# A change to a kernel

A Trainium2 kernel in raw Bass. Each change is traced through the code before it is run; then its result is given, and at the end why.

## The inputs

From the reference program:

~~~python
kernel_name = 'mk_seq_postln_d2_jaxref_r8_4bf7a7'
~~~

The reference program's inputs, by name, type and shape:

~~~text
L0_attn_x: float32 [4, 512, 128]
L0_attn_wq: float32 [1024, 128]
L0_attn_w_kv_down: float32 [64, 128]
L0_attn_w_k_up: float32 [1024, 64]
L0_attn_w_v_up: float32 [1024, 64]
L0_attn_wo: float32 [128, 1024]
L0_ffn_keys: float32 [16, 128]
L0_ffn_w1: float32 [16, 512, 128]
L0_ffn_b1: float32 [16, 512]
L0_ffn_w2: float32 [16, 128, 512]
L0_ffn_b2: float32 [16, 128]
L0_ffn_rw: float32 [16, 128]
L0_ffn_rb: float32 [16]
L1_attn_Wq: float32 [128, 128]
L1_attn_Wk: float32 [128, 128]
L1_attn_Wv: float32 [128, 128]
L1_ffn_wqkv: float32 [2, 128, 1536]
L1_ffn_q_scale: float32 [2, 64]
L1_ffn_k_scale: float32 [2, 64]
L1_ffn_wo: float32 [2, 512, 128]
L1_ffn_ln_g: float32 [2, 128]
L1_ffn_ln_b: float32 [2, 128]
L1_ffn_w1: float32 [2, 128, 682]
L1_ffn_b1: float32 [2, 682]
L1_ffn_w2: float32 [2, 341, 128]
L1_ffn_b2: float32 [2, 128]
~~~

## The kernel

This version passes the check below. Parts that the changes do not touch are left out, as marked.

~~~python
from collections import namedtuple
from contextlib import ExitStack
import numpy as np
import concourse.bass as bass
from concourse import mybir
ALU = mybir.AluOpType
ACT = mybir.ActivationFunctionType
AX = mybir.AxisListType
F32 = mybir.dt.float32
BF16 = mybir.dt.bfloat16
F32R = mybir.dt.float32r
I32 = mybir.dt.int32
# ... lines 13 to 86 left out
def wait_past(eng, sem, count):
    if not isinstance(count, int) or count > 0:
        eng.wait_ge(sem, count)
# ... lines 90 to 116 left out
def front(nc, ctx, io, keep, heads, y):
# ... lines 118 to 144 left out
    before = sb("before", [P, P])
# ... lines 146 to 327 left out
                         (before, "before"), (tile_no, "tile_no"), (place, "place"), (expert, "expert"), (segment, "segment")):
# ... lines 329 to 411 left out
    def _(pool):
# ... lines 413 to 424 left out
        def deviation(i, b):
            t = tiles(b)
            r = NB * i + b
            pool.wait_ge(mv_done, r + 1)
            nc.gpsimd.tensor_tensor(var[:, i, t], mv[:, i, t, 1], eps[:, :], ALU.add).then_inc(norm_step, 1)
            nc.gpsimd.tensor_tensor(nmean[:, i, t], mv[:, i, t, 0], neg_one[:, :], ALU.mult).then_inc(norm_step, 1)
            pool.wait_ge(norm_step, 2 * (r + 1))
            nc.gpsimd.tensor_tensor(rstd[:, i, t], var[:, i, t], neg_half[:, :], ALU.pow).then_inc(rstd_done, 1)
            pool.wait_ge(rstd_done, 2 * r + 1)
            nc.gpsimd.tensor_tensor(nbias[:, i, t], nmean[:, i, t], rstd[:, i, t], ALU.mult).then_inc(rstd_done, 1)
# ... lines 435 to 480 left out
        for n in range(NI):
# ... lines 482 to 492 left out
            if b >= 0:
                if h == 1:
                    deviation(0, b)
# ... lines 496 to 501 left out
        deviation(0, LASTB)
        send(LASTB - 1, 11, TPB * TOPK)
        for j in range(NTILE):
# ... lines 505 to 509 left out
            for b in range(LASTB):
                if j == FETCH[b] + 10:
                    deviation(1, b)
        for b in range(NB):
            if FETCH[b] + 10 >= NTILE if b < LASTB else True:
                deviation(1, b)
    @block.scalar
    def _(act):
# ... lines 518 to 538 left out
        def normalise(b, i):
            if i == 0:
                act.wait_ge(rstd_done, 2 * (b + 1))
            t = b * TPB + i
            nc.scalar.activation(x[:, t, :], x[:, t, :], ACT.Identity, scale=rstd[:, 0, t:t + 1],
                                 bias=nbias[:, 0, t:t + 1]).then_inc(norm_done, 1)
# ... lines 545 to 572 left out
        for n in range(NI):
# ... lines 574 to 585 left out
            if b >= 0 and h == 2:
                normalise(b, 0)
# ... lines 588 to 592 left out
            if b >= 0:
                if h == 2:
                    normalise(b, 1)
# ... lines 596 to 604 left out
            if b >= 0 and h == 2:
                normalise(b, 2)
# ... lines 607 to 611 left out
            if b >= 0 and h == 2:
                normalise(b, 3)
        copy_pT(NI - 1, 3)
        copy_o(NI - 1)
        for j in range(NTILE):
            gelus(j)
            if j == 1:
                for i in range(TPB):
                    normalise(LASTB, i)
# ... lines 621 to 624 left out
            if j - 1 in GATE_TILE:
                copy_gates(GATE_TILE.index(j - 1))
# ... lines 627 to 645 left out
    def _(dve):
# ... lines 647 to 677 left out
        def normalise(n):
            dve.wait_ge(r_mm, n + 1)
            dve.wait_ge(o_ev, n + 1)
            wait_past(dve, y_mm, n)
            nc.vector.tensor_tensor(oT[:, :], m_ps, o_sb[:, :], ALU.mult).then_inc(o_norm, 1)
# ... lines 683 to 688 left out
        def moments(i, b):
            if i == 0:
                dve.wait_ge(y_add, NP0 * (b + 1))
            elif b < LASTB:
                dve.wait_ge(sum_step, 3 * (b + 1))
            else:
                dve.wait_ge(sum_done, 1)
            for t in range(TPB):
                src = sum_ps[:, t * P:(t + 1) * P] if i and b == LASTB else x[:, b * TPB + t, :]
                nc.vector.bn_stats(stats[:, i, b * TPB + t, :], src).then_inc(stats_done, 1)
            dve.wait_ge(stats_done, TPB * (NB * i + b + 1))
            for t in range(b * TPB, (b + 1) * TPB):
                ins = nc.vector.bn_aggr(mv[:, i, t, :], stats[:, i, t, :])
            ins.then_inc(mv_done, 1)
# ... lines 703 to 898 left out
        for n in range(NI):
# ... lines 900 to 923 left out
            if n:
                normalise(n - 1)
            rowmax(n, 3, 0)
            rowmax(n, 3, 1)
            if b >= 0:
                if h == 1:
                    moments(0, b)
# ... lines 931 to 956 left out
        normalise(NI - 1)
        add_y(NI - 1)
        copy_xg(1)
        moments(0, LASTB)
        for j in range(NTILE):
# ... lines 962 to 1001 left out
            if j - 4 in GATE_TILE:
                add_b2(GATE_TILE.index(j - 4))
            for b in range(2):
                if 0 <= j - FETCH[b] - 7 < 3:
                    add_parts(b, j - FETCH[b] - 7)
                if j == FETCH[b] + 10:
                    moments(1, b)
# ... lines 1009 to 1015 left out
        moments(1, 2)
# ... lines 1017 to 1019 left out
        moments(1, 3)
# ... lines 1021 to 1024 left out
    def _(pe):
# ... lines 1026 to 1160 left out
        def turn_rows(j):
# ... lines 1162 to 1164 left out
            elif j == 1:
# ... lines 1166 to 1280 left out
        for j in range(NTILE):
# ... lines 1282 to 1292 left out
            if j in GATE_TILE:
                turn_gates(GATE_TILE.index(j))
            if j - 3 in GATE_TILE:
                biases(GATE_TILE.index(j - 3))
# ... lines 1297 to 1371 left out
        if m:
            act.wait_ge(self.st_done, w + 1)
        c = 2 * w * NB
        self.nc.scalar.activation(self.lead[:, w, :], self.product(m, w), ACT.Copy,
                                  scale=self.keep["first"].rot[:, c:c + 1]).then_inc(self.lead_ev, 1)
    def copy_shift(self, act):
        act.wait_ge(self.sh_mm, 1)
        self.nc.scalar.activation(self.shT[:, 0, :], self.shT_ps, ACT.Copy).then_inc(self.sh_ev, 1)
    def remain(self, dve, m, w):
        dve.wait_ge(self.lead_ev, 2 * m + w + 1)
        c = (2 * w + 1) * NB
        self.nc.vector.scalar_tensor_tensor(self.st[:, w, m, :], self.product(m, w), self.keep["first"].rot[:, c:c + 1],
                                            self.lead[:, w, :], ALU.mult, ALU.subtract).then_inc(self.st_done, 1)
    def maxima(self, dve, k):
        g = 2 * (k % 2)
        dve.wait_ge(self.max_mm, 2 * k + 2)
        self.nc.vector.tensor_reduce(self.negmax[:, 0, k // 2, g:g + 2],
                                     self.ps[:, self.bank(k, 0):self.bank(k, 0) + 2, :], AX.X, ALU.max, negate=True
                                     ).then_inc(self.max_done, 2)
    def shift(self, dve):
        dve.wait_ge(self.max_done, 16)
        dve.wait_ge(self.shp_zero, 1)
        self.nc.vector.tensor_copy(self.shp[:, :, :, 0], self.negmax[:, 0, :, :]).then_inc(self.sh_step, 1)
        dve.wait_ge(self.sh_step, 1)
        self.nc.vector.tensor_tensor(self.shp[:, :, :, 1], self.negmax[:, 0, :, :], self.shp[:, :, :, 0], ALU.subtract
                                     ).then_inc(self.sh_step, 1)
def attention1(nc, keep, tiles):
    def sb(name, shape, dt=F32):
        return tiles.tile("c_sb_" + name, shape, dt)
    def sem(name):
        return nc.alloc_semaphore("c_" + name)
    ps = keep["ps"]
    m_ps = ps[:, 7, :]
    o_ps = ps[:, 6, :]
    shT_ps = o_ps.bitcast(BF16)[:, 0:S]
    head = keep["head"]
    lead, st, negmax, shp, shT, oneb = head.lead, head.st, head.negmax, head.shp, head.shT, head.oneb
    qk_mm, lead_ev, st_done = head.qk_mm, head.lead_ev, head.st_done
    max_mm, max_done = head.max_mm, head.max_done
    sh_step, sh_mm, sh_ev = head.sh_step, head.sh_mm, head.sh_ev
    first = keep["first"]
    wq, wk, wv, rot, identb = first.wq, first.wk, first.wv, first.rot, first.identb
    v_all = sb("v_all", [P, NT, P])
    v1 = sb("v1", [P, 2, TPB, 4, 32])
    pT = sb("pT", [P, 2, 4, TPB, S])
    oT = sb("oT", [P, S])
    rcp = sb("rcp", [P, TPB, 4])
    att = sb("att", [P, TPB, 4, HD1])
    n_stats = sb("n_stats", [P, NT, 6])
    n_mv = sb("n_mv", [P, NT, 2])
    n_var = sb("n_var", [P, NT])
    n_rstd = sb("n_rstd", [P, NT])
    eps = sb("eps", [P, TPB])
    neg_half = sb("neg_half", [P, TPB])
    x, xT, xs, ident = keep["x"], keep["xT"], keep["xT_full"], keep["ident"]
    v1_zero = sem("v1_zero")
    v_mm = sem("v_mm")
    v_ev = sem("v_ev")
    e_mm = sem("e_mm")
    exp_done = sem("exp_done")
    v1_done = sem("v1_done")
    pv_mm = sem("pv_mm")
    oT_ev = sem("oT_ev")
    oT_mm = sem("oT_mm")
    rcp_done = sem("rcp_done")
    att_done = sem("att_done")
    x_add = sem("x_add")
    n_const = sem("n_const")
    stats_done = sem("stats_done")
    mv_done = sem("mv_done")
    var_done = sem("var_done")
    rstd_done = sem("rstd_done")
    norm_done = sem("norm_done")
    n_mm = sem("n_mm")
    low_ev = sem("low_ev")
    high_ev = sem("high_ev")
    kept = sem("kept")
    NQ = NB * QUADS
    NUNIT = 8
    ALL = NQ * NUNIT
# ... lines 1452 to 1457 stand in the diff
        return AHEAD + 2 * e if e < ALL - AHEAD else ALL + e
    def pair_no(turn):
        return turn % 3 if turn < 2 * ALL - NUNIT else 1 + (turn + 1) % 2
    def pair(turn):
        return slice(2 * pair_no(turn), 2 * pair_no(turn) + 2)
    FREE = [turn for turn in range(2 * ALL) if pair_no(turn) == 0][-1]
    def wait_bank(pe, turn, i):
        last = turn - 1
        while last >= 0 and pair_no(last) != pair_no(turn):
            last -= 1
        if last < 0:
            return
        if last < AHEAD:
            pe.wait_ge(max_done, 2 * last + i + 1)
        elif last >= 2 * ALL - AHEAD:
            pe.wait_ge(exp_done, 2 * (last - ALL) + i + 1)
        elif (last - AHEAD) % 2 == 0:
            pe.wait_ge(exp_done, last - AHEAD + i + 1)
        else:
            pe.wait_ge(max_done, last - AHEAD - 1 + 2 * AHEAD + i + 1)
    def split(k):
        return k // NUNIT, k % NUNIT // 2, 2 * (k % 2)
    def gpsimd(pool, local):
        nc.gpsimd.memset(v1[:, :, :, :, :], 0.0).then_inc(v1_zero, 1)
        pool.wait_ge(v1_zero, 1)
        nc.gpsimd.memset(v1[:, :, :, :, HD1:HD1 + 1], 1.0).then_inc(v1_zero, 1)
        nc.gpsimd.memset(eps[:, :], EPS).then_inc(n_const, 1)
        nc.gpsimd.memset(neg_half[:, :], -0.5).then_inc(n_const, 1)
        pool.wait_ge(v1_zero, 2)
        pool.wait_ge(n_const, 2)
        def values_in(m):
            b, q = m // QUADS, m % QUADS
            pool.wait_ge(v_ev, b + 1)
            if m >= 2:
                pool.wait_ge(pv_mm, m - 1)
            nc.gpsimd.tensor_copy(v1[:, m % 2, :, :, 0:HD1],
                                  v_all[:, b * TPB:(b + 1) * TPB, q * 32:(q + 1) * 32]
                                  .rearrange("p t (g d) -> p t g d", g=4)).then_inc(v1_done, 1)
        def add(m):
            b, q = m // QUADS, m % QUADS
            pool.wait_ge(att_done, m + 1)
            xs = x[:, b * TPB:(b + 1) * TPB, q * 32:(q + 1) * 32]
            nc.gpsimd.tensor_tensor(xs, xs, att[:, :, :, :].rearrange("p t g d -> p t (g d)"), ALU.add
                                    ).then_inc(x_add, 1)
        def deviation(b):
            t = slice(b * TPB, (b + 1) * TPB)
            pool.wait_ge(mv_done, b + 1)
            nc.gpsimd.tensor_tensor(n_var[:, t], n_mv[:, t, 1], eps[:, :], ALU.add).then_inc(var_done, 1)
            pool.wait_ge(var_done, b + 1)
            nc.gpsimd.tensor_tensor(n_rstd[:, t], n_var[:, t], neg_half[:, :], ALU.pow).then_inc(rstd_done, 1)
        def save(b):
            ts = slice(b * TPB, (b + 1) * TPB)
# ... lines 1510 to 1521 stand in the diff
        for b in range(LAST):
            save(b)
        deviation(LAST)
        save(LAST)
    def scalar(act, local):
        def leading(m, w):
            act.wait_ge(qk_mm, 2 * m + w + 1)
            act.wait_ge(st_done, 2 * m + w - 1)
            c = 2 * w * NB + m // QUADS
            nc.scalar.activation(lead[:, w, :], m_ps, ACT.Copy, scale=rot[:, c:c + 1]).then_inc(lead_ev, 1)
        def copy_v(b):
            act.wait_ge(v_mm, b + 1)
            nc.scalar.activation(v_all[:, b * TPB:(b + 1) * TPB, :].rearrange("p t d -> p (t d)"), o_ps, ACT.Copy
                                 ).then_inc(v_ev, 1)
        def copy_shift(m):
            act.wait_ge(sh_mm, m + 1)
            if m >= 2:
                act.wait_ge(e_mm, 2 * NUNIT * (m - 1))
            nc.scalar.activation(shT[:, m % 2, :], shT_ps, ACT.Copy).then_inc(sh_ev, 1)
        def exps(e):
            m, t, g = split(e)
            if e % NUNIT == 0 and m >= 2:
                act.wait_ge(pv_mm, m - 1)
            for i in range(2):
                act.wait_ge(e_mm, 2 * e + i + 1)
                nc.scalar.activation(pT[:, m % 2, g + i, t, :], ps[:, pair(exp_turn(e)).start + i, :], ACT.Exp,
                                     scale=SCALE).then_inc(exp_done, 1)
        def copy_o(m):
            act.wait_ge(pv_mm, m + 1)
            if m:
                act.wait_ge(oT_mm, m)
            nc.scalar.activation(oT[:, :], o_ps, ACT.Copy).then_inc(oT_ev, 1)
        leading(2, 0)
        for m in range(NQ):
            e = m * NUNIT
            exps(e)
            if m == 0:
                leading(2, 1)
                copy_v(0)
            elif m + 2 < NQ:
                leading(m + 2, 1)
            exps(e + 1)
            if m == 0:
                copy_v(1)
            exps(e + 2)
            if m == 0:
                copy_v(2)
            exps(e + 3)
            if m == 0:
                copy_v(3)
            exps(e + 4)
            if m + 3 < NQ:
                leading(m + 3, 0)
            if m == NQ - 1:
                local.copy_qk(0)
            if m:
                copy_o(m - 1)
            exps(e + 5)
            if m == NQ - 1:
                local.squares(0)
            exps(e + 6)
            if m + 1 < NQ:
                copy_shift(m + 1)
            exps(e + 7)
        local.copy_v(0, 0)
        local.copy_v(1, 1)
        local.copy_qk(1)
        copy_o(NQ - 1)
        local.copy_qT(0, 0)
        local.copy_kT(0, 0)
        local.squares(1)
        def low_half():
            act.wait_ge(n_mm, NB)
            nc.scalar.activation(xs[0:64, LAST, 0:S], m_ps[0:64, :], ACT.Copy).then_inc(low_ev, 1)
        return low_half
    def vector(dve, local, tables):
        def remain(m, w):
            dve.wait_ge(lead_ev, 2 * m + w + 1)
            if m >= 4:
                dve.wait_ge(e_mm, 2 * NUNIT * (m - 3))
            c = (2 * w + 1) * NB + m // QUADS
            nc.vector.scalar_tensor_tensor(st[:, w, m % 4, :], m_ps, rot[:, c:c + 1], lead[:, w, :],
                                           ALU.mult, ALU.subtract).then_inc(st_done, 1)
        def maxima(k):
            m, t, g = split(k)
            if k % NUNIT == 0 and m >= 2:
                dve.wait_ge(sh_step, 2 * (m - 1))
            for i in range(2):
                dve.wait_ge(max_mm, 2 * k + i + 1)
                nc.vector.tensor_reduce(negmax[:, m % 2, t, g + i:g + i + 1], ps[:, pair(max_turn(k)).start + i, :],
                                        AX.X, ALU.max, negate=True).then_inc(max_done, 1)
        def shift_lead(m):
            dve.wait_ge(max_done, 2 * NUNIT * (m + 1))
            dve.wait_ge(sh_mm, m)
            nc.vector.tensor_copy(shp[:, :, :, 0], negmax[:, m % 2, :, :]).then_inc(sh_step, 1)
        def shift_remain(m):
            dve.wait_ge(sh_step, 2 * m + 1)
            nc.vector.tensor_tensor(shp[:, :, :, 1], negmax[:, m % 2, :, :], shp[:, :, :, 0], ALU.subtract
                                    ).then_inc(sh_step, 1)
        def normalise(m):
            dve.wait_ge(oT_mm, m + 1)
            if m:
                dve.wait_ge(x_add, m)
            o4 = m_ps.rearrange("p (t g c) -> p t g c", t=TPB, g=4)
            nc.vector.reciprocal(rcp[:, :, :], o4[:, :, :, HD1]).then_inc(rcp_done, 1)
            dve.wait_ge(rcp_done, m + 1)
            nc.vector.tensor_tensor(att[:, :, :, :], o4[:, :, :, 0:HD1],
                                    rcp[:, :, :, None].broadcast_to([P, TPB, 4, HD1]), ALU.mult
                                    ).then_inc(att_done, 1)
        def moments(b):
            dve.wait_ge(x_add, QUADS * (b + 1))
            for n in range(b * TPB, (b + 1) * TPB):
                nc.vector.bn_stats(n_stats[:, n, :], x[:, n, :]).then_inc(stats_done, 1)
            dve.wait_ge(stats_done, TPB * (b + 1))
            for n in range(b * TPB, (b + 1) * TPB):
                ins = nc.vector.bn_aggr(n_mv[:, n, :], n_stats[:, n, :])
            ins.then_inc(mv_done, 1)
        def standard(b):
            dve.wait_ge(rstd_done, b + 1)
            for n in range(b * TPB, (b + 1) * TPB):
                ins = nc.vector.tensor_scalar(x[:, n, :], x[:, n, :], n_mv[:, n, 0:1], n_rstd[:, n:n + 1],
                                              ALU.subtract, ALU.mult)
            ins.then_inc(norm_done, 1)
        def low_half(b):
            dve.wait_ge(n_mm, b + 1)
            nc.vector.tensor_copy(xs[0:64, b, 0:S], m_ps[0:64, :]).then_inc(low_ev, 1)
        def high_half(b):
            dve.wait_ge(n_mm, b + 1)
            if b == LAST:
                dve.wait_ge(low_ev, NB)
            nc.vector.tensor_copy(xs[64:P, b, 1:S + 1], m_ps[64:P, :]).then_inc(high_ev, 1)
        maxima(8)
        remain(2, 0)
        maxima(9)
        maxima(10)
        for m in range(NQ - 1):
            k = m * NUNIT + AHEAD
            maxima(k)
            if m == 0:
                remain(2, 1)
            maxima(k + 1)
            if m and m + 2 < NQ:
                remain(m + 2, 1)
            if m == 2:
                tables()
            maxima(k + 2)
# ... lines 1668 to 1676 stand in the diff
                remain(m + 3, 0)
# ... lines 1678 to 1698 stand in the diff
        local.rope_c(1, 1)
        return moments, standard, high_half
    def tensor(pe, local):
        def project(m, w):
            b, q = m // QUADS, m % QUADS
            pe.wait_ge(st_done, 2 * m + w)
            if m >= 5 and w == 0:
                pe.wait_ge(att_done, m - 4)
            nc.tensor.matmul(m_ps, (wq, wk)[w][:, q * P:(q + 1) * P], xT[:, b, :],
                             start=True, stop=True).then_inc(qk_mm, 1)
        def project_v(b):
            if b:
                pe.wait_ge(v_ev, b)
            else:
                pe.wait_ge(sh_ev, 1)
            for t in range(TPB):
                ins = nc.tensor.matmul(o_ps[:, t * P:(t + 1) * P], xT[:, b, t * P:(t + 1) * P], wv[:, :],
                                       start=True, stop=True)
            ins.then_inc(v_mm, 1)
        def max_scores(k):
            m, i, g0 = split(k)
            u = max_turn(k)
            if k % NUNIT == 0:
                pe.wait_ge(st_done, 2 * (m + 1))
            for g in (g0, g0 + 1):
                r = slice(32 * g, 32 * g + 32)
                wait_bank(pe, u, g - g0)
                nc.tensor.matmul(ps[:, pair(u).start + g - g0, :], st[r, 0, m % 4, i * P:(i + 1) * P],
                                 st[r, 1, m % 4, :], start=True, stop=True).then_inc(max_mm, 1)
        def exp_scores(e):
            m, t, g0 = split(e)
            u = exp_turn(e)
            if e % NUNIT == 0:
                pe.wait_ge(sh_ev, m + 1)
            for g in (g0, g0 + 1):
                r = slice(32 * g, 32 * g + 32)
                wait_bank(pe, u, g - g0)
                nc.tensor.matmul(ps[:, pair(u).start + g - g0, :], st[r, 1, m % 4, t * P:(t + 1) * P],
                                 st[r, 0, m % 4, :], start=True, stop=False, skip_group_check=True)
            for g in (g0, g0 + 1):
                r = slice(32 * g, 32 * g + 32)
                nc.tensor.matmul(ps[:, pair(u).start + g - g0, :], oneb[r, :], shT[r, m % 2, :],
                                 start=False, stop=True, skip_group_check=True).then_inc(e_mm, 1)
        def turn_shift(m):
            pe.wait_ge(sh_step, 2 * (m + 1))
            if m == 1:
                pe.wait_ge(v_ev, NB)
            else:
                pe.wait_ge(oT_ev, m - 1)
            for i in range(TPB):
                ins = nc.tensor.transpose(shT_ps[:, i * P:(i + 1) * P],
                                          shp[:, i, :, :].rearrange("p g c -> p (g c)"), identb[:, :])
            ins.then_inc(sh_mm, 1)
        def sums(m, t):
            if t == 0:
                pe.wait_ge(v1_done, m + 1)
                pe.wait_ge(sh_ev, min(m + 2, NQ))
                if m:
                    pe.wait_ge(oT_ev, m)
            pe.wait_ge(exp_done, 2 * (NUNIT * m + 2 * (t + 1)))
            for g in range(4):
                ins = nc.tensor.matmul(ps[32 * g:32 * g + 32, 6, :], v1[:, m % 2, t, g, :], pT[:, m % 2, g, t, :],
                                       start=(t == 0), stop=(t == TPB - 1), skip_group_check=True)
            if t == TPB - 1:
                ins.then_inc(pv_mm, 1)
        def turn_o(m):
            pe.wait_ge(oT_ev, m + 1)
# ... lines 1766 to 1775 stand in the diff
        def turn_x(b):
# ... lines 1777 to 1787 stand in the diff
        project(2, 0)
        for k in range(NUNIT, AHEAD):
            max_scores(k)
        for m in range(NQ):
            for r in range(NUNIT):
                e = m * NUNIT + r
                exp_scores(e)
                if e + AHEAD < ALL:
                    max_scores(e + AHEAD)
                if m == 0 and r == 0:
                    project(2, 1)
                if m == 0 and r < NB:
                    project_v(r)
                if m and r < TPB:
                    sums(m - 1, r)
                if r == 2 and m >= 2:
                    turn_o(m - 2)
                if r == 4 and m + 3 < NQ:
                    project(m + 3, 0)
                if r == 6 and m + 1 < NQ:
# ... lines 1808 to 1819 stand in the diff
        local.project_v(1, 1)
        turn_o(NQ - 2)
        sums(NQ - 1, 2)
        sums(NQ - 1, 3)
        local.project_qk(1, 1)
        turn_o(NQ - 1)
        local.turn_qk(0, 0)
        local.turn_qk(0, 1)
        return turn_x
    def first_banks(pe):
        pe.wait_ge(exp_done, 2 * (FREE - ALL + 1))
    def batch_ready(pe, b):
        pe.wait_ge(low_ev, b + 1)
        pe.wait_ge(high_ev, b + 1)
    def score_banks(pe):
        pe.wait_ge(exp_done, 2 * ALL)
    def sum_bank(pe):
        pe.wait_ge(oT_ev, NQ)
    return Ahead(gpsimd, scalar, vector, tensor, first_banks, batch_ready, score_banks, sum_bank)
class Tiles:
    def __init__(self, nc, ctx):
        self.nc, self.ctx, self.known = nc, ctx, {}
    def tile(self, name, shape, dt=F32):
        if name not in self.known:
            self.known[name] = self.ctx.enter_context(self.nc.sbuf_tensor(name, shape, dt))
        return self.known[name]
    def share(self):
        pT, v_all = self.known["c_sb_pT"], self.known["c_sb_v_all"]
        even, odd = (pT[:, k, :, :, :].rearrange("p g t s -> p (g t) s") for k in range(2))
        def flat(half, a, b):
            return half[:, a:b, :].rearrange("p a s -> p (a s)")
        views = dict(qk_raw=even[:, 0:2, :], sqr=flat(even, 2, 4), qk_c=even[:, 4:6, :], qk_s=even[:, 6:8, :],
                     qk_r=even[:, 8:10, :], k_n=even[:, 10, :],
                     qT=flat(even, 11, 13).rearrange("p (w a n) -> p w a n", w=2, a=NH2 // 2),
                     kT=flat(even, 13, 16).rearrange("p (w m a n) -> p w m a n", w=2, m=2, a=3),
                     probT=flat(odd, 0, 2)[:, 0:6 * P].rearrange("p (k n) -> p k n", k=2),
                     rden_x=odd[:, 2, :].rearrange("p (h d) -> p h d", d=HD2), o_sb=odd[:, 3, :],
                     v=v_all[:, :, :].rearrange("p (b t) d -> p b (t d)", b=NB))
        for name, view in views.items():
            self.known["l_sb_" + name] = view
        views = dict(hT=odd[:, 4, :], hn=odd[:, 5, :].rearrange("p (t d) -> p t d", d=D), hnT=odd[:, 6:8, :],
                     gl=odd[:, 8:10, :], hid=odd[:, 10:16, :].rearrange("p (a k) s -> p a k s", a=2))
        for name, view in views.items():
            self.known["g_sb_" + name] = view
Ahead = namedtuple("Ahead", "gpsimd scalar vector tensor first_banks batch_ready score_banks sum_bank")
Local = namedtuple("Local", "tables gpsimd scalar vector tensor qkT_ev exp_done pT_ev o_ev y_add")
LocalPool = namedtuple("LocalPool", "clear start step")
LocalScalar = namedtuple("LocalScalar", "step first last copy_qk squares copy_v copy_qT copy_kT")
LocalVector = namedtuple("LocalVector", "clear step first last rope_c squares rope_sum")
LocalTensor = namedtuple("LocalTensor", "step first last project_qk project_v turn_qk")
Mlp = namedtuple("Mlp", "gpsimd scalar vector tensor first_banks batch_ready score_banks sum_bank f_norm_done")
MlpPool = namedtuple("MlpPool", "clear deviation add_x3 final_deviation")
MlpScalar = namedtuple("MlpScalar", "shift copy_hn batch last")
MlpVector = namedtuple("MlpVector", "moments normalise batch last")
MlpTensor = namedtuple("MlpTensor", "turn_x turn_h turn_hn up batch last")
def local_attention(nc, keep, tiles, layer):
    def head(k, i):
        return 4 * (k // 2) + 2 * i + k % 2
    def keys(t, i):
        if t:
            return slice(i * KEYS, (i + 1) * KEYS)
        return slice(2 * i * P, (2 * i + 1) * P)
    def blocks(t, a):
        a = a.rearrange("p (a n) -> p a n", n=P)
        return a if t else a[:, 0:3:2, :]
    def sb(name, shape):
        return tiles.tile("l_sb_" + name, shape)
    def sem(name):
        return nc.alloc_semaphore(f"l{layer}_" + name)
    ps = keep["ps"]
    o_ps = ps[:, 6, :]
    m_ps = ps[:, 7, :]
    PAIRS = NH2 // 2
    tab_c = sb(f"tab_c{layer}", [P, TPB, 2, HD2])
    tab_s = sb(f"tab_s{layer}", [P, TPB, 2, HD2])
    pre = keep["pre"]
    wqkv, wo, qks = pre.wqkv[layer], pre.wo[layer], pre.qks[layer]
    base_c, base_s, wmask, identb = pre.base_c, pre.base_s, pre.wmask, keep["first"].identb
    qk_raw = sb("qk_raw", [P, 2, INNER])
    sqr = sb("sqr", [P, 2 * INNER])
# ... lines 1900 to 2012 left out
    def scalar(act):
# ... lines 2014 to 2019 left out
        def squares(n):
            act.wait_ge(raw_done, n + 1)
            wait_past(act, ssq_sum, n)
            nc.scalar.activation(sqr[:, :], qk_raw[:, :, :].rearrange("p a n -> p (a n)"), ACT.Square
                                 ).then_inc(sqr_done, 1)
# ... lines 2025 to 2063 left out
        def step(n):
# ... lines 2065 to 2081 left out
            if n + 2 < NT:
                squares(n + 2)
# ... lines 2084 to 2095 left out
        def first(low_half):
# ... lines 2097 to 2103 left out
            low_half()
            copy_pT(0, 0, 3)
            copy_kT(1, 1)
            squares(2)
        return LocalScalar(step, first, last, copy_qk, squares, copy_v, copy_qT, copy_kT)
    def vector(dve):
# ... lines 2110 to 2112 left out
        def rope_c(n, t):
            if n == 0:
                dve.wait_ge(tab_done, 3)
            dve.wait_ge(raw_done, n + 1)
            wait_past(dve, rope_add, n)
            nc.vector.tensor_tensor(qk_c[:, :, :].rearrange("p w (g d) -> p w g d", d=HD2), raw,
                                    tab(tab_c, t, 0, HD2), ALU.mult).then_inc(c_mul, 1)
# ... lines 2120 to 2124 left out
        def squares(n):
            dve.wait_ge(sqr_done, n + 1)
            nc.vector.tensor_reduce(ssq[:, :], sqr[:, :].rearrange("p (g d) -> p g d", d=HD2), AX.X, ALU.add
                                    ).then_inc(ssq_sum, 1)
            dve.wait_ge(ssq_sum, n + 1)
            wait_past(dve, rn_step, 2 * n)
            nc.vector.tensor_scalar(ssqc[:, :], ssq[:, :], 1e-24, None, ALU.max).then_inc(ssq_done, 1)
# ... lines 2132 to 2148 left out
        def normalise(n):
            dve.wait_ge(r_mm, n + 1)
            dve.wait_ge(o_ev, n + 1)
            wait_past(dve, y_mm, n)
            nc.vector.tensor_tensor(oT[:, :], m_ps, o_sb[:, :], ALU.mult).then_inc(o_norm, 1)
# ... lines 2154 to 2156 left out
        def step(n):
# ... lines 2158 to 2160 left out
            if n + 1 < NT:
                squares(n + 1)
# ... lines 2163 to 2167 left out
            if n:
                normalise(n - 1)
            copy_pT(n, t, 2)
            reciprocal(n, t)
            if n + 2 < NT:
                rope_c(n + 2, (t + 2) % TPB)
            if n:
                add_y(n - 1)
        def last(mlp):
# ... lines 2177 to 2182 left out
            normalise(n - 1)
            copy_pT(n, t, 2)
            reciprocal(n, t)
            mlp.moments(0)
            add_y(n - 1)
            mlp.normalise(0)
            normalise(n)
            add_y(n)
        def first(moments, standard, high_half):
            rowmax(0, 0, 0)
            rowmax(0, 0, 1)
            moments(NB - 1)
            squares(1)
            copy_pT(0, 0, 0)
            standard(NB - 1)
# ... lines 2198 to 2200 left out
            high_half(NB - 1)
            copy_pT(0, 0, 2)
            reciprocal(0, 0)
            rope_c(2, 2)
        return LocalVector(clear, step, first, last, rope_c, squares, rope_sum)
    def tensor(pe, ahead):
# ... lines 2207 to 2324 left out
        def last(mlp):
# ... lines 2326 to 2328 left out
            mlp.turn_x(0)
# ... lines 2330 to 2340 left out
            mlp.turn_x(1)
# ... lines 2342 to 2344 left out
        def first(turn_x):
# ... lines 2346 to 2353 left out
            turn_x(NB - 1)
# ... lines 2355 to 2358 left out
def gated_mlp(nc, keep, tiles, layer):
# ... lines 2360 to 2379 left out
    LAST = NB - 1
# ... lines 2381 to 2409 left out
    def y_ps(b, t):
        if b == LAST and not onward:
            return ps[:, (7, 0, 1, 2)[t], 0:P]
        return ps[:, 7, t * P:(t + 1) * P]
    def gpsimd(pool):
# ... lines 2415 to 2420 left out
        def deviation(b):
            t = slice(b * TPB, (b + 1) * TPB)
            pool.wait_ge(mv_done, b + 1)
            nc.gpsimd.tensor_tensor(var[:, t], mv[:, t, 1], eps[:, :], ALU.add).then_inc(var_done, 1)
            pool.wait_ge(var_done, b + 1)
            nc.gpsimd.tensor_tensor(rstd[:, t], var[:, t], neg_half[:, :], ALU.pow).then_inc(rstd_done, 1)
# ... lines 2427 to 2436 left out
        return MlpPool(clear, deviation, add_x3, final_deviation)
    def scalar(act):
# ... lines 2439 to 2466 left out
        def last(local):
            local.copy_qk(0)
            local.squares(0)
            gelu(LAST, 0)
            local.copy_v(0, 0)
            gelu(LAST, 1)
            local.copy_v(1, 1)
            gelu(LAST, 2)
            copy_x2(LAST - 1)
            local.copy_qk(1)
            local.copy_qT(0, 0)
            copy_x2(LAST)
            local.copy_kT(0, 0)
            local.squares(1)
        return MlpScalar(shift, copy_hn, batch, last)
    def vector(dve):
        def moments(b):
            dve.wait_ge(h_mm, b + 1)
            for t in range(TPB):
                nc.vector.bn_stats(stats[:, b * TPB + t, :], ps[:, 1, t * P:(t + 1) * P]).then_inc(stats_done, 1)
            dve.wait_ge(stats_done, TPB * (b + 1))
            for t in range(TPB):
                ins = nc.vector.bn_aggr(mv[:, b * TPB + t, :], stats[:, b * TPB + t, :])
            ins.then_inc(mv_done, 1)
        def normalise(b):
            dve.wait_ge(rstd_done, b + 1)
            if b:
                dve.wait_ge(hn_mm, b)
            for t in range(TPB):
                n = b * TPB + t
                ins = nc.vector.tensor_scalar(hn[:, t, :], ps[:, 1, t * P:(t + 1) * P], mv[:, n, 0:1],
                                              rstd[:, n:n + 1], ALU.subtract, ALU.mult)
            ins.then_inc(hn_done, 1)
# ... lines 2500 to 2517 left out
        def final_moments(b):
            for n in range(b * TPB, (b + 1) * TPB):
                if b == LAST:
                    dve.wait_ge(y_add, n - LAST * TPB + LAST + 1)
# ... lines 2522 to 2534 left out
        def add_tiles():
            dve.wait_ge(x3_add, NB)
            for t in range(TPB):
                n = LAST * TPB + t
                dve.wait_ge(y_mm, LAST + t + 1)
                nc.vector.tensor_tensor(x[:, n, :], y_ps(LAST, t), x[:, n, :], ALU.add
                                        ).then_inc(y_add, 1)
        def batch(b):
# ... lines 2543 to 2545 left out
            if b + 1 < NB:
                moments(b + 1)
            gate(b, 1)
            if b + 1 < NB:
                normalise(b + 1)
# ... lines 2551 to 2553 left out
            if onward or b < LAST:
# ... lines 2555 to 2559 left out
        def last(local):
            local.rope_c(0, 0)
            gate(LAST, 0)
            local.squares(0)
            gate(LAST, 1)
            gate(LAST, 2)
            local.rope_sum(0)
            add(LAST)
            local.rope_c(1, 1)
        return MlpVector(moments, normalise, batch, last)
    def tensor(pe, ahead):
# ... lines 2571 to 2574 left out
        def turn_x(b):
            pe.wait_ge(ahead.y_add, TPB * (b + 1))
            if b:
                pe.wait_ge(x1_ev, 2 * b)
            else:
                pe.wait_ge(ahead.qkT_ev, 3 * NT)
            turn(0, lambda t: x[:, b * TPB + t, :], x1_mm)
# ... lines 2582 to 2614 left out
        def down(b):
# ... lines 2616 to 2622 left out
            for t in range(TPB):
# ... lines 2624 to 2627 left out
                if b == LAST and not onward and t + 1 < TPB:
# ... lines 2629 to 2633 left out
        def batch(b):
            if b and b + 1 < NB:
                turn_x(b + 1)
# ... lines 2637 to 2646 left out
        def last(local):
            local.project_qk(0, 0)
            up(LAST, 0)
            up(LAST, 1)
            local.project_v(0, 0)
            local.project_v(1, 1)
            up(LAST, 2)
            turn_x2(LAST - 1)
            local.project_qk(1, 1)
            down(LAST)
            local.turn_qk(0, 0)
            turn_x2(LAST)
            local.turn_qk(0, 1)
        return MlpTensor(turn_x, turn_h, turn_hn, up, batch, last)
# ... lines 2661 to 2671 left out
def layers(nc, ctx, io, keep, out):
# ... lines 2673 to 2680 left out
    def _(pool):
        local, mlp = [a.gpsimd(pool) for a in locals_], [a.gpsimd(pool) for a in mlps]
# ... lines 2683 to 2688 left out
        mlp[0].deviation(0)
        mlp[0].deviation(1)
        locals_[1].tables(nc.gpsimd)
        mlp[0].deviation(2)
        mlp[0].deviation(3)
# ... lines 2694 to 2696 left out
        mlp[1].deviation(0)
        mlp[1].add_x3(0)
        mlp[1].deviation(1)
        mlp[1].add_x3(1)
        for b in range(1, NB):
            mlp[1].final_deviation(b - 1)
            if b + 1 < NB:
                mlp[1].deviation(b + 1)
# ... lines 2705 to 2708 left out
        local, mlp = [a.scalar(act) for a in locals_], [a.scalar(act) for a in mlps]
# ... lines 2710 to 2723 left out
        local, mlp = [a.vector(dve) for a in locals_], [a.vector(dve) for a in mlps]
# ... lines 2725 to 2739 left out
        local = [locals_[0].tensor(pe, att), locals_[1].tensor(pe, mlps[0])]
# ... lines 2741 to 2879 left out
~~~

## The check

Each version is built for the chip and then run in the instruction-level simulator with its race detector on. The run must end, and the outputs must be finite and agree with the reference within bounds. A version can fail by a data race, a semaphore race, a deadlock, NaN or inf, wrong values, a read of memory that it has not written, or a refusal by the build. The simulator fills memory that was never written with NaN and refuses most reads of bytes that still belong to an earlier tile.

## Change 1, to the kernel above

~~~diff
--- before.py
+++ after.py
@@ -1452,6 +1452,7 @@
     AHEAD = 11
     SCALE = HD1 ** -0.5
     LAST = NB - 1
+    READY = (9, 11, NQ - 2)
     def max_turn(k):
         return k if k < AHEAD else 2 * k - AHEAD + 1
     def exp_turn(e):
@@ -1510,12 +1511,11 @@
             pool.wait_ge(norm_done, b + 1)
             nc.gpsimd.tensor_copy(keep["x3"][:, ts, :], x[:, ts, :]).then_inc(kept, 1)
         for m in range(NQ):
-            if m == NQ - 1:
-                for b in range(LAST):
-                    deviation(b)
             values_in(m)
             if m >= 2:
                 add(m - 2)
+            if m in READY:
+                deviation(READY.index(m))
         local.start()
         add(NQ - 2)
         add(NQ - 1)
@@ -1668,9 +1668,20 @@
             maxima(k + 3)
             if m >= 2:
                 normalise(m - 2)
+            if m in READY:
+                moments(READY.index(m))
             maxima(k + 4)
             shift_lead(m + 1)
             shift_remain(m + 1)
+            if m - 1 in READY:
+                standard(READY.index(m - 1))
+            if m == NQ - 3:
+                low_half(0)
+                high_half(0)
+            if m == NQ - 2:
+                low_half(1)
+                high_half(1)
+                standard(2)
             if m + 2 < NQ:
                 maxima(k + 5)
             if m + 3 < NQ:
@@ -1678,21 +1689,11 @@
             if m + 2 < NQ:
                 maxima(k + 6)
                 maxima(k + 7)
-        moments(0)
-        moments(1)
-        standard(0)
-        low_half(0)
-        high_half(0)
-        moments(2)
-        normalise(NQ - 3)
-        standard(1)
-        local.rope_c(0, 0)
-        low_half(1)
-        high_half(1)
-        standard(2)
-        local.squares(0)
         low_half(2)
         high_half(2)
+        normalise(NQ - 3)
+        local.rope_c(0, 0)
+        local.squares(0)
         normalise(NQ - 2)
         local.rope_sum(0)
         normalise(NQ - 1)
@@ -1766,10 +1767,8 @@
             pe.wait_ge(st_done, min(2 * (m + 5), 2 * NQ))
             if m:
                 pe.wait_ge(att_done, m)
-            if m == NQ - 3:
-                pe.wait_ge(high_ev, 1)
-            if m == NQ - 2:
-                pe.wait_ge(high_ev, LAST)
+            if m >= NQ - 4:
+                pe.wait_ge(high_ev, min(m - NQ + 6, LAST))
             for i in range(TPB):
                 ins = nc.tensor.transpose(m_ps[:, i * P:(i + 1) * P], oT[:, i * P:(i + 1) * P], ident[:, :])
             ins.then_inc(oT_mm, 1)
@@ -1777,11 +1776,9 @@
             pe.wait_ge(norm_done, b + 1)
             if b == LAST:
                 pe.wait_ge(att_done, NQ)
-            elif b:
-                pe.wait_ge(high_ev, b)
-                pe.wait_ge(att_done, NQ - 2)
             else:
-                pe.wait_ge(att_done, NQ - 3)
+                wait_past(pe, high_ev, b)
+                pe.wait_ge(att_done, NQ - 4 if b < 2 else NQ - 3)
             for t in range(TPB):
                 ins = nc.tensor.transpose(m_ps[:, t * P:(t + 1) * P], x[:, b * TPB + t, :], ident[:, :])
             ins.then_inc(n_mm, 1)
@@ -1808,12 +1805,14 @@
                     turn_shift(m + 1)
                 if r == 7 and m + 3 < NQ:
                     project(m + 3, 1)
-                if m == NQ - 2 and r == 7:
+                if m == NQ - 3 and r == 4:
                     turn_x(0)
+                if m == NQ - 3 and r == 7:
+                    turn_x(1)
+                if m == NQ - 1 and r == 0:
+                    turn_x(2)
                 if m == NQ - 1 and r == 3:
                     local.project_qk(0, 0)
-                if m == NQ - 1 and r in (4, 5):
-                    turn_x(r - 3)
                 if m == NQ - 1 and r > 5:
                     sums(m, r - 6)
         local.project_v(0, 0)
~~~

### Trace

1. The hunks in order.
 - `READY = (9, 11, NQ - 2)`: a new constant tuple, in Python only.
 - Pool: the block `if m == NQ - 1: for b in range(LAST): deviation(b)` goes. `deviation(READY.index(m))` now follows `add(m - 2)`. It touches n_var, n_rstd, mv_done, var_done and rstd_done.
 - Vector loop: `moments` at m in READY, `standard` one trip later, `low_half`/`high_half` of batch 0 at m == NQ-3, and those of batch 1 plus `standard(2)` at m == NQ-2. They touch x, n_stats, n_mv, xs, m_ps (bank 7), low_ev, high_ev and norm_done.
 - Vector tail: only `low_half(2)`, `high_half(2)`, then the `normalise` calls and `local` steps remain.
 - `turn_o`: the high_ev wait becomes `if m >= NQ - 4: pe.wait_ge(high_ev, min(m - NQ + 6, LAST))`.
 - `turn_x`: waits on high_ev b and on att_done NQ-4 or NQ-3.
 - Tensor loop: `turn_x(0)` at (NQ-3, r 4), `turn_x(1)` at (NQ-3, r 7), `turn_x(2)` at (NQ-1, r 0).

2. Numbers. A quad slice is 32 of 128 columns, so QUADS = 4. Three early batches plus the last give NB = 4 and LAST = 3. Hence NQ = 16, ALL = 128 and READY = (9, 11, 14). The vector loop runs m = 0..14 and the tensor loop m = 0..15. No index into READY goes out of range, because `.index` is guarded by `in READY`.

3. Pool order: does `deviation(0)` at pool m = 9 block something that `moments(0)` needs? `moments(0)` waits `x_add >= 4`, which is add(0..3), issued by pool m = 5. On the vector side at m = 9, `normalise(7)` comes first and waits `x_add >= 7`, that is add(6) at pool m = 8. Pool m = 9 runs add(7), with att_done >= 8 from that same normalise(7), then waits mv_done >= 1. Everything moves forward. At m = 11, `moments(1)` needs x_add >= 8, which is add(7) at pool m = 9. At m = 14, `moments(2)` needs x_add >= 12, which is add(11) at pool m = 13, fed by normalise(11) at vector m = 13. No cycle arises here.

4. Is `standard(0)` at vector m = 10 safe against writers of x batch 0? add(0..3) were awaited through `x_add >= 4`, and later adds touch other batches. `standard` waits `rstd_done >= 1`, which pool reaches at m = 9 after mv_done, so n_mv and n_rstd are written by then. At m = 12, `standard(1)` waits rstd_done >= 2, given at pool m = 11. x is in order.

5. Does writing xs batch 0 at vector m = 13 hit a projection still reading that batch? `project(m, w)` uses `xT[:, b, :]` with b = m // 4, so batch 0 ends with project(3, 1) at PE m = 0 and the project_v calls also end at m = 0. `low_half` waits n_mm, raised by a later PE instruction, and the Trainium skill states that matmuls complete in program order. The xs write is ordered after those reads.

6. Bank 7 on PE near the end, in issue order:
 - m = 12: turn_o(10) at r 2, project(15, 0) at r 4, project(15, 1) at r 7;
 - m = 13: turn_o(11) at r 2, turn_x(0) at r 4, turn_x(1) at r 7;
 - m = 14: turn_o(12) at r 2;
 - m = 15: turn_x(2) at r 0, turn_o(13) at r 2.
 `turn_x(0)` waits att_done >= 12, the count after normalise(11), the last reader. `turn_x(1)` waits high_ev >= 1. `turn_x(2)` waits high_ev >= 2 and att_done >= 13. As overwrite protection these counts are right, so a bank race is not the concern. Whether they can be reached is the next question.

7. PE m = 13 against vector m = 13. With k = 115 the vector queue holds maxima(115), maxima(116), remain(15, 1), maxima(117), maxima(118), normalise(11), maxima(119), shift_lead(14), shift_remain(14), low_half(0), high_half(0), maxima(120) onward. PE r 4 has issued max_scores(119) before `turn_x(0)`, whose waits are norm_done >= 1 (m = 10) and att_done >= 12. Both arrive, n_mm becomes 1, and high_half(0) makes high_ev 1. At r 6, turn_shift(14) needs sh_step >= 30, from shift_remain(14) ahead of low_half(0). At r 7, `turn_x(1)` needs high_ev >= 1 and norm_done >= 2. It proceeds and n_mm becomes 2.

8. PE m = 14, r 2 calls `turn_o(m - 2)` = turn_o(12). Its new guard gives 12 >= 12, and the wait is high_ev >= min(12 - 16 + 6, 3) = 2. Who raises high_ev to 2? Only `high_half(1)`, whose sole call is under `if m == NQ - 2`, at vector m = 14.

9. Vector m = 14, k = 123, in queue order: maxima(123), (124), (125), (126); then `normalise(m - 2)` = normalise(12); `moments(2)`; maxima(127); shift_lead(15); shift_remain(15); low_half(1); high_half(1); standard(2). `normalise(12)` begins `dve.wait_ge(oT_mm, m + 1)`, which is oT_mm >= 13. The thirteenth oT_mm increment is the last transpose of turn_o(12): `ins.then_inc(oT_mm, 1)`.

10. Can anything break the loop? turn_o(12) on PE stands before its transposes, waiting for high_ev 2. high_half(1) on the vector queue stands behind normalise(12), which waits for turn_o(12). The skill gives VectorE a strict FIFO, so high_half(1) cannot pass the blocked wait. ScalarE raises only low_ev, and only in `low_half` for LAST. The earlier high_half(0) gives 1, not 2. No other printed line increments high_ev. The cycle is closed and does not depend on timing.

11. Could PE stop earlier, or the vector engine stop before normalise(12)? maxima(123) to (126) need max_scores(123..126). PE m = 14 issues max_scores(123), (124), (125) at r 0..2 before turn_o(12), while max_scores(126) belongs to r 3. The vector engine therefore waits first in maxima(126), for a matmul behind turn_o(12). The cycle is the same with an even earlier stop: high_half(1) remains unreachable.

12. The remaining places: turn_o(13) would want high_ev 3 from high_half(2) in the vector tail, which needs turn_x(2) at PE m = 15 r 0; vector normalise(13) now comes after it, so that pair would not cycle. `local.rope_c`, `squares` and `rope_sum` keep their order after the halves; their decisive lines are partly left out.

13. Weighing: no race, build fault or unwritten read shows in the printed lines, and the high_ev/oT_mm cycle at m = 14 occurs on every schedule. The forecast is that the run stops there with PE waiting for high_ev 2 and the vector engine waiting on PE.

Verdict before the run: it deadlocks (chance of passing: 3 in 100).

### Result

The version deadlocked.

~~~text
DeadlockException: Deadlock detected!
simulate(): machine quiescent with 49 timeline(s) still parked — deadlock:
  core 0 I-15378: parked on SemWait { wait: SyncWait { sync_type: semaphore, id: 120, ant_name: Some("c_att_done"), wait_mode: sem_ge_imm, wait_value: Some(13), wait_reg: None }, receive_overhead_ns: 35 }
  core 0 I-16591: parked on SemWait { wait: SyncWait { sync_type: semaphore, id: 113, ant_name: Some("c_e_mm"), wait_mode: sem_ge_imm, wait_value: Some(231), wait_reg: None }, receive_overhead_ns: 8 }
  core 0 I-18662: parked on SemWait { wait: SyncWait { sync_type: semaphore, id: 105, ant_name: Some("c_max_mm"), wait_mode: sem_ge_imm, wait_value: Some(253), wait_reg: None }, receive_overhead_ns: 7 }
[cut]
~~~

## Trying a fix

Steps 8 to 11 found it. The cut message fits: `c_e_mm` 231 is exps(115), `c_max_mm` 253 is maxima(126), both behind turn_o(12); `c_att_done` 13 fits Pool's add(12). The halves of batch 1 must precede maxima(126); after maxima(122), turn_x(1) needs nothing later from the vector engine.

~~~diff
--- before.py
+++ after.py
@@ -1680,6 +1680,4 @@
                 high_half(0)
             if m == NQ - 2:
-                low_half(1)
-                high_half(1)
                 standard(2)
             if m + 2 < NQ:
@@ -1690,4 +1688,7 @@
                 maxima(k + 6)
                 maxima(k + 7)
+            if m == NQ - 3:
+                low_half(1)
+                high_half(1)
         low_half(2)
         high_half(2)
~~~

PE issues `max_scores(122)` before `turn_x(1)`, so the vector engine reaches the moved halves and raises high_ev to 2 before turn_o(12) needs it. Then `standard(2)` needs only scores through 127, and `turn_x(2)` feeds the tail's `high_half(2)` before turn_o(13). Bank 7 keeps its guards. The remaining risk is a race or a second stall in the `local` steps, whose lines are partly left out; it looks small beside the closed cycle. Chance of passing: 87 in 100.

The patched version passed the check.

The run confirms that the cycle is gone; the patched version was not run on a chip. The patch cures the fault: no wait or READY entry is removed, and the halves of batch 1 move one vector trip earlier. The forecast's "needs only scores through 127" is false: `standard(2)` also waits `rstd_done` >= 3, from Pool's deviation(2). The head of trip 14, before `maxima(k)`, is the same queue position.

## Why change 1 failed

The rule comes from the code's waits and the Trainium skill's strict FIFO for VectorE: a vector result that PE waits for must not be queued behind a vector wait that needs a matmul after that PE wait. Before the change the first high_ev guard stood in turn_o(13) at PE m = 15, after max_scores(127), and the halves of batches 0 to 2 stood in the vector tail, behind no unissued scores. A chip would hang too (not run there).

The trace in hindsight. The forecast of a deadlock was right. Steps 8 to 11 decided it, and step 11 gave the stop that the run met.

Step 13 names the "high_ev/oT_mm cycle", which the code does close; the vector edge met in the run is the max_mm wait, since normalise(12) and its oT_mm wait are not reached, as step 11 had found. Recounted and right: k = 123 in step 9, sh_step 30 in step 7, high_ev 2 in step 8 and 3 in step 12.

Step 2 inferred QUADS and NB; the message's counts agree. Step 5 took xs and xT to be the same bytes, without a printed line. Step 12's turn_o(13) waits also stand in the patched version and did not lock there. Step 12 is false where it says that `local.rope_c` and `squares` keep their order after the halves: before the change `local.rope_c(0, 0)` stood ahead of `low_half(1)` and `local.squares(0)` ahead of `low_half(2)`, and the change moves both behind `high_half(2)`. The patched version keeps that move, so it was not the fault.

To carry over. When a change adds a PE wait on a vector result inside a pipelined loop, list every vector wait queued before that result, including score tiles issued later in the same PE trip, and check that none needs, directly or through another engine, a matmul or transpose after the new wait.
